# A change to a kernel

A Trainium2 kernel in Tile for eight cores. Each change is traced through the code before it is run; then its result is given, and at the end why.

## The inputs

From the reference program:

~~~python
kernel_name = 'mk_xattn_ffn_d1_seqx_r8_bac557'
~~~

The reference program's inputs, by name, type and shape, before any split over the cores:

~~~text
x: bfloat16 [16, 56, 512]
ctx_4096: bfloat16 [16, 1500, 512]
L0_xattn_Wq: bfloat16 [512, 512]
L0_xattn_bq: bfloat16 [512]
L0_xattn_Wk: bfloat16 [512, 512]
L0_xattn_bk: bfloat16 [512]
L0_ffn_gate_w: bfloat16 [16, 512]
L0_ffn_bias: bfloat16 [16]
L0_ffn_Wg: bfloat16 [16, 256, 512]
L0_ffn_Wu: bfloat16 [16, 256, 512]
L0_ffn_Wd: bfloat16 [16, 512, 256]
L0_ffn_Sg: bfloat16 [256, 512]
L0_ffn_Su: bfloat16 [256, 512]
L0_ffn_Sd: bfloat16 [512, 256]
~~~

## The kernel

This version passes the check below.

~~~python
from concourse import bass, mybir
BF = mybir.dt.bfloat16
F32 = mybir.dt.float32
I32 = mybir.dt.int32
ACTF = mybir.ActivationFunctionType
ALU = mybir.AluOpType
AX = mybir.AxisListType
ENG = mybir.EngineType
GROUP = [list(range(8))]
SHARD = ("core_a", "core_b", "hbm")
T = 56
NT = 12
FULL = 11
REST = 92
EPS = 1e-5
def input_shard_spec():
    return {
        "x": (SHARD, None, None),
        "ctx_4096": (SHARD, None, None),
        "L0_ffn_Wg": (SHARD, None, None),
        "L0_ffn_Wu": (SHARD, None, None),
        "L0_ffn_Wd": (SHARD, None, None),
    }
def kernel(tc, ins, outs):
    nc = tc.nc
    out = outs[0]
    x, ctx = ins["x"], ins["ctx_4096"]
    Wq, bq, Wk = ins["L0_xattn_Wq"], ins["L0_xattn_bq"], ins["L0_xattn_Wk"]
    gw, gb = ins["L0_ffn_gate_w"], ins["L0_ffn_bias"]
    Wg, Wu, Wd = ins["L0_ffn_Wg"], ins["L0_ffn_Wu"], ins["L0_ffn_Wd"]
    Sg, Su, Sd = ins["L0_ffn_Sg"], ins["L0_ffn_Su"], ins["L0_ffn_Sd"]
    with tc.sbuf_pool(name="sb", bufs=1) as sb, tc.sbuf_pool(name="wk", bufs=3) as wk, \
            tc.psum_pool(name="ptr", bufs=4) as ptr, tc.psum_pool(name="ps", bufs=2) as pS, \
            tc.psum_pool(name="pc", bufs=2) as pC:
        def st(shape, dt, name):
            return sb.tile(shape, dt, name=name)
        def bank(pool, name, dt=F32):
            return pool.tile([128, 512 if dt == F32 else 1024], dt, name=name, tag="t")
        xall = [st([128, 8, 4, T], BF, f"xall{b}") for b in range(2)]
        cwall = [st([128, 8, T], BF, f"cwall{b}") for b in range(2)]
        recv0 = st([128, 8, 4, T], BF, "recv0")
        recv1 = [st([128, 8, 2, T], BF, f"recv1{h}") for h in range(2)]
        gat0 = st([T, 8, 512], BF, "gat0")
        gat1 = [st([T, 8, 256], BF, f"gat1{h}") for h in range(2)]
        nc.scalar.preload_act_table_set("natural_log_exp_and_others")
        epst = st([128, 1], F32, "epst")
        onesb = st([128, 128], BF, "onesb")
        meanb = st([128, 128], BF, "meanb")
        ident = st([128, 128], BF, "ident")
        hot = st([128, 16, 128], BF, "hot")
        diag = [st([128, T], BF, f"diag{b}") for b in range(2)]
        scx = [st([T, 20], F32, f"scx{b}") for b in range(2)]
        nc.vector.memset(onesb[:], 1.0)
        nc.vector.memset(epst[:], EPS)
        nc.gpsimd.affine_select(out=ident[:], in_=onesb[:], pattern=[[-1, 128]], compare_op=ALU.is_equal, fill=0.0, base=0, channel_multiplier=1)
        nc.vector.memset(meanb[:], 1.0 / 512)
        nc.gpsimd.memset(hot[:], 1.0)
        for b in range(2):
            nc.vector.memset(diag[b][:], 0.0)
            nc.vector.memset(cwall[b][:], 0.0)
            nc.vector.memset(scx[b][:], 1e30)
        nc.gpsimd.affine_select(out=hot[:], in_=hot[:], pattern=[[-1, 16], [0, 128]], compare_op=ALU.is_equal, fill=0.0, base=0, channel_multiplier=1)
        sel = st([128, 2, 128], BF, "sel")
        pid = nc.gpsimd.partition_id()
        nc.gpsimd.tensor_copy(sel[:], hot[:, bass.ds(pid * 2, 2), :])
        xs = st([112, 512], BF, "xs")
        nc.sync.dma_start(out=xs[:], in_=x[:, :, :].rearrange("b t d -> (b t) d"))
        wq = st([128, 4, 512], BF, "wq")
        nc.sync.dma_start(out=wq[:], in_=Wq[:, :].rearrange("(k p) d -> p k d", p=128))
        wkk = st([128, 4, 512], BF, "wkk")
        nc.sync.dma_start(out=wkk[:], in_=Wk[:, :].rearrange("(k p) d -> p k d", p=128))
        cx = []
        for b in range(2):
            c = st([128, NT, 512], BF, f"cx{b}")
            main = ctx[b, 0:FULL * 128, :].rearrange("(p i) d -> p i d", i=FULL)
            r0 = FULL * 128
            for lo, hi in ((0, 3), (3, 5), (5, 7), (7, 9), (9, 11)):
                nc.sync.dma_start(out=c[:, lo + 1:hi + 1, :], in_=main[:, lo:hi, :])
                if lo == 0:
                    nc.sync.dma_start(out=c[0:80, 0, :], in_=ctx[b, r0:r0 + 80, :])
                    nc.sync.dma_start(out=c[80:92, 0, :], in_=ctx[b, r0 + 80:r0 + 92, :])
            cx.append(c)
        bqT = st([128, 4], BF, "bqT")
        nc.scalar.dma_start(out=bqT[:], in_=bq[:].rearrange("(k p) -> p k", p=128))
        gws = st([16, 512], BF, "gws")
        nc.scalar.dma_start(out=gws[:], in_=gw[:, :])
        gbb = st([T, 16], BF, "gbb")
        nc.scalar.dma_start(out=gbb[:], in_=gb[:].rearrange("(o e) -> o e", o=1).to_broadcast((T, 16)))
        wraw = {}
        for e in range(2):
            for nm, w in (("g", Wg), ("u", Wu)):
                t = st([128, 2, 512], BF, f"w{nm}{e}")
                nc.sync.dma_start(out=t[:], in_=w[e].rearrange("(i p) h -> p i h", p=128))
                wraw[nm, e] = t
        for e in range(2):
            t = st([128, 4, 256], BF, f"wd{e}")
            nc.sync.dma_start(out=t[:], in_=Wd[e].rearrange("(k p) i -> p k i", p=128))
            wraw["d", e] = t
        for nm, w in (("g", Sg), ("u", Su)):
            t = st([128, 2, 512], BF, f"s{nm}")
            nc.sync.dma_start(out=t[:], in_=w[:, :].rearrange("(i p) h -> p i h", p=128))
            wraw[nm, 2] = t
        t = st([128, 4, 256], BF, "sd")
        nc.sync.dma_start(out=t[:], in_=Sd[:, :].rearrange("(k p) i -> p k i", p=128))
        wraw["d", 2] = t
        flip = [0]
        def evac(dst, src, on=None):
            flip[0] ^= 1
            if on == "v" or on is None and flip[0]:
                nc.vector.tensor_copy(dst, src)
            else:
                nc.scalar.copy(dst, src)
        def transposes(dst, srcs, rows=128, on=None):
            ps = bank(ptr, "tr", BF)
            v = ps[:, 0:len(srcs) * rows].rearrange("p (n r) -> p n r", r=rows)
            for i, s in enumerate(srcs):
                nc.tensor.transpose(v[:, i, :], s, ident[0:rows, 0:rows])
            evac(dst, v, on)
        with tc.collective(replica_groups=GROUP, sems=10, shared_outs=[
                xall[0][:], xall[1][:], cwall[0][0:16], cwall[1][0:16], recv0[:], recv1[0][:], recv1[1][:], gat0[:], gat1[0][:], gat1[1][:]]) as cc, \
                tc.manual_schedule(engines={ENG.PE, ENG.Activation, ENG.DVE}):
            sems = list(cc.sems)
            bs = st([112, 6], F32, "bs1")
            mv = st([112, 2], F32, "mv1")
            nc.vector.bn_stats(bs[:], xs[:])
            nc.vector.bn_aggr(mv[:], bs[:])
            rs = st([112, 1], F32, "rs1")
            nc.scalar.activation(rs[:], mv[:, 1:2], ACTF.Ln, bias=epst[0:112])
            nc.scalar.activation(rs[:], rs[:], ACTF.Exp, scale=-0.5)
            xn = st([112, 512], BF, "xn1")
            nc.vector.tensor_scalar(xn[:], xs[:], mv[:, 0:1], rs[:], ALU.subtract, ALU.mult)
            scr = bank(pC, "scr")
            def warm(n):
                for _ in range(n):
                    nc.tensor.matmul(scr[:], onesb[:], onesb[:].unsqueeze(1).to_broadcast((128, 4, 128)), start=True, stop=True)
            warm(5)
            warm(4)
            xnT = st([128, 4, 112], BF, "xnT1")
            transposes(xnT[:], [xn[:, k * 128:(k + 1) * 128] for k in range(4)], 112, "v")
            wqT = st([128, 4, 512], BF, "wqT")
            for d in range(4):
                transposes(wqT[:, :, d * 128:(d + 1) * 128], [wq[:, d, k * 128:(k + 1) * 128] for k in range(4)], on="vs"[d % 2])
            cT = [st([128, NT, 4, 128], BF, f"cT{b}") for b in range(2)]
            rows = [REST] + [128] * FULL
            def ctx_tile(b, j, on):
                r = rows[j]
                ps = bank(ptr, "tr", BF)
                v = ps[:, 0:512].rearrange("p (k r) -> p k r", k=4)
                for k in range(4):
                    nc.tensor.transpose(v[:, k, 0:r], cx[b][0:r, j, k * 128:(k + 1) * 128], ident[0:r, 0:r])
                evac(cT[b][:, j, :, 0:r], v[:, :, 0:r], on)
            def project(dst, w, src, scale=None):
                for h in range(2):
                    P = bank(pC, "pq")
                    for d in (2 * h, 2 * h + 1):
                        o = P[:, (d % 2) * 112:(d % 2 + 1) * 112]
                        for k in range(4):
                            nc.tensor.matmul(o, w[:, k, d * 128:(d + 1) * 128], src[:, k, :], start=(k == 0), stop=(k == 3))
                    v = P[:, 0:224].rearrange("p (k t) -> p k t", k=2)
                    o = dst[:, 2 * h:2 * h + 2]
                    if scale is None:
                        nc.vector.tensor_tensor(o, v, bqT[:, 2 * h:2 * h + 2].unsqueeze(2).to_broadcast((128, 2, 112)), ALU.add)
                    elif h == 0:
                        nc.vector.tensor_scalar(o, v, scale, None, ALU.mult)
                    else:
                        nc.scalar.activation(o, v, ACTF.Copy, scale=scale)
            qT = st([128, 4, 112], BF, "qT")
            project(qT, wqT, xnT)
            ctx_tile(0, 1, "v")
            ctx_tile(0, 2, "s")
            ctx_tile(0, 3, "v")
            q2 = st([128, 4, 112], BF, "q2")
            project(q2, wkk, qT, 512.0 ** -0.5)
            S = {}
            pm = [[st([128, T], BF, f"pm{b}{h}") for h in range(2)] for b in range(2)]
            def score(b, *js):
                for j in js:
                    h = j // 6
                    first = j in (1, 6)
                    if first:
                        S[b, h] = bank(pS, f"S{b}{h}")
                    o = (j % 6) * T
                    for k in range(4):
                        nc.tensor.matmul(S[b, h][0:rows[j], o:o + T], cT[b][:, j, k, 0:rows[j]], q2[:, k, b * T:(b + 1) * T],
                                         start=(first and k == 0), stop=False, skip_group_check=True)
            def tile_max(b, h, lo, hi, dst):
                nc.vector.tensor_reduce(dst[:], S[b, h][:, lo * T:hi * T].rearrange("p (i t) -> p t i", t=T), AX.X, ALU.max)
            def max_first(b):
                tile_max(b, 0, 1, 6, pm[b][0])
                nc.vector.tensor_tensor(pm[b][0][0:REST], pm[b][0][0:REST], S[b, 0][0:REST, 0:T], ALU.max)
            def max_rest(b):
                tile_max(b, 1, 0, 6, pm[b][1])
                nc.vector.tensor_tensor(pm[b][0][:], pm[b][0][:], pm[b][1][:], ALU.max)
            def max_second(b):
                tile_max(b, 1, 0, 4, pm[b][1])
                nc.vector.tensor_tensor(pm[b][0][:], pm[b][0][:], pm[b][1][:], ALU.max)
            def max_third(b):
                tile_max(b, 1, 4, 6, pm[b][1])
                nc.vector.tensor_tensor(pm[b][0][:], pm[b][0][:], pm[b][1][:], ALU.max)
            def row_max(b):
                pt = bank(pC, "pt", BF)
                nc.tensor.transpose(pt[0:T, 0:128], pm[b][0][:], ident[:])
                mx = st([T, 1], F32, f"mx{b}")
                nc.vector.tensor_reduce(mx[:], pt[0:T, 0:128], AX.X, ALU.max)
                nc.vector.tensor_scalar(diag[b][0:T, :], ident[0:T, 0:T], mx[:], -1.0, ALU.mult, ALU.mult)
            at = [st([128, NT, T], BF, f"at{b}") for b in range(2)]
            def exps(b):
                d = diag[b][:].unsqueeze(1)
                S0, S1 = S[b, 0], S[b, 1]
                nc.tensor.matmul(S0[:, T:6 * T], onesb[:], d.to_broadcast((128, 5, T)), start=False, stop=False, skip_group_check=True)
                nc.tensor.matmul(S0[0:REST, 0:T], onesb[:, 0:REST], diag[b][:], start=False, stop=True, skip_group_check=True)
                nc.tensor.matmul(S1[:, 0:6 * T], onesb[:], d.to_broadcast((128, 6, T)), start=False, stop=True, skip_group_check=True)
                nc.scalar.activation(at[b][:, 1:6, :], S0[:, T:6 * T].rearrange("p (i t) -> p i t", t=T), ACTF.Exp)
                nc.scalar.activation(at[b][0:REST, 0, :], S0[0:REST, 0:T], ACTF.Exp)
                return nc.scalar.activation(at[b][:, 6:12, :], S1[:, 0:6 * T].rearrange("p (i t) -> p i t", t=T), ACTF.Exp)
            A = {}
            order = (1, 2, 3, 4, 5, 0, 6, 7, 8, 9, 10, 11)
            x2T = [st([128, 4, T], F32, f"x2T{b}") for b in range(2)]
            xc = [st([128, 4, T], F32, f"xc{b}") for b in range(2)]
            xn2 = [st([128, 4, T], BF, f"xn2{b}") for b in range(2)]
            xlo = [st([128, 4, T], BF, f"xlo{b}") for b in range(2)]
            sq = [st([128, 4, T], BF, f"sq{b}") for b in range(2)]
            rc = [st([128, T], F32, f"rc{b}") for b in range(2)]
            rstd = {}
            def row_sums(b):
                A[b, 0], A[b, 1] = bank(pC, f"A0{b}"), bank(pC, f"A1{b}")
                for j in order:
                    nc.tensor.matmul(A[b, 1][:, 2 * T:3 * T], onesb[0:rows[j], :], at[b][0:rows[j], j, :], start=(j == 1), stop=(j == 11), skip_group_check=True)
            def attend(b, h):
                for dk in range(2):
                    for j in order:
                        c0 = (2 * h + dk) * 128
                        nc.tensor.matmul(A[b, h][:, dk * T:(dk + 1) * T], cx[b][0:rows[j], j, c0:c0 + 128], at[b][0:rows[j], j, :],
                                         start=(dk == 0 and j == 1), stop=(dk == 1 and j == 11), skip_group_check=True)
            def recip(b):
                nc.vector.reciprocal(rc[b][:], A[b, 1][:, 2 * T:3 * T])
            tmp = [st([128, 4, T], F32, f"tmp{b}") for b in range(2)]
            x2b = [st([128, 4, T], BF, f"x2b{b}") for b in range(2)]
            def residual(b, h):
                t = tmp[b][:, 2 * h:2 * h + 2]
                xv = xT[:, 2 * h:2 * h + 2, b * T:(b + 1) * T]
                nc.vector.tensor_tensor(t, A[b, h][:, 0:2 * T].rearrange("p (k t) -> p k t", k=2), rc[b][:].unsqueeze(1).to_broadcast((128, 2, T)), ALU.mult)
                nc.gpsimd.tensor_tensor(x2T[b][:, 2 * h:2 * h + 2], t, xv, ALU.add)
                nc.vector.tensor_tensor(x2b[b][:, 2 * h:2 * h + 2], t, xv, ALU.add)
            def mean_mm(b):
                M = A[b, "m"] = bank(pC, f"M{b}")
                for k in range(4):
                    nc.tensor.matmul(M[:, 0:T], meanb[:], x2b[b][:, k, :], start=(k == 0), stop=(k == 3))
            def center(b):
                for h in range(2):
                    o = xc[b][:, 2 * h:2 * h + 2]
                    nc.vector.tensor_tensor(o, x2T[b][:, 2 * h:2 * h + 2], A[b, "m"][:, 0:T].unsqueeze(1).to_broadcast((128, 2, T)), ALU.subtract)
                    nc.scalar.activation(sq[b][:, 2 * h:2 * h + 2], o, ACTF.Square)
            def var_mm(b):
                V = A[b, "v"] = bank(pC, f"V{b}")
                for k in range(4):
                    nc.tensor.matmul(V[:, 0:T], meanb[:], sq[b][:, k, :], start=(k == 0), stop=(k == 3))
            def rstd_act(b):
                r = st([128, T], F32, f"r{b}")
                nc.scalar.activation(r[:], A[b, "v"][:, 0:T], ACTF.Ln, bias=epst[:])
                nc.scalar.activation(r[:], r[:], ACTF.Exp, scale=-0.5)
                rstd[b] = r[:].unsqueeze(1).to_broadcast((128, 4, T))
            def rstd_newton(b):
                v = st([128, T], F32, f"v{b}")
                nc.vector.tensor_scalar(v[:], A[b, "v"][:, 0:T], EPS, None, ALU.add)
                y = st([128, T], I32, f"y{b}")
                h = st([128, T], F32, f"h{b}")
                nc.vector.tensor_scalar(y[:], v[:].bitcast(I32), -0.5, float(0x5F3759DF), ALU.mult, ALU.add)
                yf = y[:].bitcast(F32)
                rstd[b] = yf.unsqueeze(1).to_broadcast((128, 4, T))
                def step():
                    nc.vector.tensor_tensor(h[:], yf, yf, ALU.mult)
                    nc.vector.scalar_tensor_tensor(h[:], h[:], -0.5, v[:], ALU.mult, ALU.mult)
                    nc.vector.scalar_tensor_tensor(yf, h[:], 1.5, yf, ALU.add, ALU.mult)
                return step
            def normed(b):
                nc.vector.tensor_tensor(xn2[b][:], xc[b][:], rstd[b], ALU.mult)
                n = cc.remote_dma_broadcast_einops(xall[b][:], xn2[b][:], remote_sem=sems[b], repeat="R p k t -> S p R k t")
                cc.wait_inc(sems[b], n, acquire=[xall[b][:]])
                nc.gpsimd.tensor_tensor(xc[b][:], xc[b][:], rstd[b], ALU.mult)
                nc.gpsimd.tensor_tensor(xlo[b][:], xc[b][:], xn2[b][:], ALU.subtract)
            gwT = st([128, 4, 16], BF, "gwT")
            lgs = {}
            def gate_mm(b):
                lg = lgs[b] = bank(pC, f"lg{b}")
                for h, src in enumerate((xn2[b], xlo[b])):
                    for k in range(4):
                        nc.tensor.matmul(lg[0:T, 0:16], src[:, k, :], gwT[:, k, :], start=(h == 0 and k == 0), stop=(h == 1 and k == 3))
            def gate(b):
                lg = lgs[b]
                th = st([T, 16], F32, f"th{b}")
                sc = scx[b]
                nc.scalar.activation(th[:], lg[0:T, 0:16], ACTF.Tanh, scale=0.5)
                nc.vector.tensor_scalar(th[:], th[:], 0.5, 0.5, ALU.mult, ALU.add)
                nc.vector.tensor_tensor(sc[:, 0:16], th[:], gbb[:], ALU.add)
                m8 = st([T, 8], F32, f"m8{b}")
                nc.vector.max(m8[:], sc[:, 0:16])
                nc.vector.memset(m8[:, 4:8], 1e30)
                rep = st([T, 20], F32, f"rep{b}")
                nc.vector.match_replace(rep[:], m8[:], sc[:], 0.0)
                w = st([T, 16], F32, f"w{b}")
                ws = st([T, 1], F32, f"ws{b}")
                nc.vector.scalar_tensor_tensor(w[:], sc[:, 0:16], 1.0, rep[:, 0:16], ALU.mult, ALU.subtract, accum_out=ws[:])
                nc.vector.tensor_scalar(ws[:], ws[:], 1e-20, None, ALU.add)
                nc.vector.reciprocal(ws[:], ws[:])
                cw = st([T, 16], BF, f"cw{b}")
                nc.vector.tensor_scalar(cw[:], w[:], ws[:], None, ALU.mult)
                return cw
            def send_cw(b, cw):
                ps = bank(pS, "cwt", BF)
                nc.tensor.transpose(ps[0:16, 0:T], cw[:], ident[0:T, 0:T])
                cwT = st([16, T], BF, f"cwT{b}")
                nc.vector.tensor_copy(cwT[:], ps[0:16, 0:T])
                n = cc.remote_dma_broadcast_einops(cwall[b][0:16], cwT[:], remote_sem=sems[2 + b], repeat="R p t -> S p R t")
                cc.wait_inc(sems[2 + b], n, acquire=[cwall[b][0:16]])
            wT = {}
            todo = []
            for e in range(3):
                for nm in ("g", "u"):
                    wT[nm, e] = st([128, 4, 256], BF, f"w{nm}T{e}")
                wT["d", e] = st([128, 2, 512], BF, f"wdT{e}")
            def w_in(on, nm, e, i):
                transposes(wT[nm, e][:, :, i * 128:(i + 1) * 128], [wraw[nm, e][:, i, k * 128:(k + 1) * 128] for k in range(4)], on=on)
            def w_out(on, e, i):
                transposes(wT["d", e][:, i, :].rearrange("p (k r) -> p k r", k=4), [wraw["d", e][:, k, i * 128:(i + 1) * 128] for k in range(4)], on=on)
            for e in range(2):
                for nm in ("g", "u"):
                    for i in range(2):
                        todo.append((w_in, (nm, e, i)))
            for e in range(2):
                for i in range(2):
                    todo.append((w_out, (e, i)))
            for nm in ("g", "u"):
                for i in range(2):
                    todo.append((w_in, (nm, 2, i)))
            for i in range(2):
                todo.append((w_out, (2, i)))
            def fill(n, on):
                for c in range(n):
                    f, a = todo.pop(0)
                    f(on[c % len(on)], *a)
            cwB = {}
            def spread_cw(b):
                for e in range(2):
                    P = bank(pS, "cwp")
                    nc.tensor.matmul(P[:, 0:448], sel[:, e, :], cwall[b][:].rearrange("p r t -> p (r t)"), start=True, stop=True)
                    t = wk.tile([128, 448], BF, name="cwB", tag=f"cwB{e}")
                    nc.scalar.activation(t[:], P[:, 0:448], ACTF.Copy, scale=0.5)
                    cwB[b, e] = t
            z = [st([128, 4, 448], BF, f"z{b}") for b in range(2)]
            pend = {}
            def up_mm(nm, b, e, i):
                P = bank(ptr, nm.upper())
                for k in range(4):
                    nc.tensor.matmul(P[:, 0:448], wT[nm, e][:, k, i * 128:(i + 1) * 128], xall[b][:, :, k, :], start=(k == 0), stop=(k == 3))
                return P
            def unit_g(b, e, i):
                G = up_mm("g", b, e, i)
                s = wk.tile([128, 448], F32, name="s", tag="s")
                nc.scalar.activation(s[:], G[:, 0:448], ACTF.Tanh, scale=0.5)
                pend[b, e, i] = [G, None, s]
            def unit_u(b, e, i):
                pend[b, e, i][1] = up_mm("u", b, e, i)
            def unit_mm(b, e, i):
                unit_g(b, e, i)
                unit_u(b, e, i)
            def unit_gu(b, e, i):
                G, U, s = pend[b, e, i]
                t = wk.tile([128, 448], BF, name="t", tag="tt", bufs=4)
                a = wk.tile([128, 448], BF, name="a", tag="ta", bufs=2)
                nc.vector.scalar_tensor_tensor(a[:], s[:], 1.0, G[:, 0:448], ALU.add, ALU.mult)
                nc.vector.tensor_tensor(t[:], U[:, 0:448], a[:], ALU.mult)
                pend[b, e, i] = t
            def unit_cw(b, e, i):
                nc.vector.tensor_tensor(z[b][:, e * 2 + i, :], pend[b, e, i][:], cwB[b, e][:], ALU.mult)
            def down(b, k, dst):
                D = bank(pS, "D")
                for j in range(4):
                    nc.tensor.matmul(D[:, 0:448], wT["d", j // 2][:, j % 2, k * 128:(k + 1) * 128], z[b][:, j, :], start=(j == 0), stop=(j == 3))
                evac(dst, D[:, 0:448].rearrange("p (r t) -> p r t", t=T))
            zs = [st([128, 2, T], BF, f"zs{b}") for b in range(2)]
            def shared(b):
                P = bank(pC, "sh")
                for j, nm in enumerate(("g", "u")):
                    for i in range(2):
                        o = (j * 2 + i) * T
                        for k in range(4):
                            nc.tensor.matmul(P[:, o:o + T], wT[nm, 2][:, k, i * 128:(i + 1) * 128], xn2[b][:, k, :], start=(j == 0 and i == 0 and k == 0), stop=(j == 1 and i == 1 and k == 3), skip_group_check=True)
                s = st([128, 2 * T], F32, f"shs{b}")
                a = st([128, 2 * T], F32, f"sha{b}")
                nc.scalar.activation(s[:], P[:, 0:2 * T], ACTF.Tanh, scale=0.5)
                nc.vector.scalar_tensor_tensor(a[:], s[:], 1.0, P[:, 0:2 * T], ALU.add, ALU.mult)
                nc.vector.scalar_tensor_tensor(zs[b][:].rearrange("p i t -> p (i t)"), P[:, 2 * T:4 * T], 0.5, a[:], ALU.mult, ALU.mult)
            fo = [st([T, 512], BF, f"fo{b}") for b in range(2)]
            def finish(b, k0, n, src):
                O = bank(pC, "O")
                for k in range(n):
                    for i in range(2):
                        nc.tensor.matmul(O[:, k * T:(k + 1) * T], wT["d", 2][:, i, (k0 + k) * 128:(k0 + k + 1) * 128], zs[b][:, i, :], start=(k == 0 and i == 0), stop=False, skip_group_check=True)
                for r in range(8):
                    nc.tensor.matmul(O[:, 0:n * T], ident[:], src[:, r].rearrange("p k t -> p (k t)"), start=False, stop=(r == 7), skip_group_check=True)
                f = st([128, n, T], BF, f"f{b}{k0}")
                nc.vector.tensor_tensor(f[:], O[:, 0:n * T].rearrange("p (k t) -> p k t", t=T), x2T[b][:, k0:k0 + n, :], ALU.add)
                return f
            def token_major(b, k0, n, f):
                ps = bank(pC, "ot", BF)
                for k in range(n):
                    nc.tensor.transpose(ps[0:T, k * 128:(k + 1) * 128], f[:, k, :], ident[:])
                nc.vector.tensor_copy(fo[b][:, k0 * 128:(k0 + n) * 128], ps[0:T, 0:n * 128])
            def gather(b, lo, dst, s):
                n = dst.shape[2]
                inc = cc.remote_dma_broadcast_einops(dst[:], fo[b][:, lo:lo + n], remote_sem=s, repeat="R p d -> S p R d")
                cc.wait_inc(s, inc, acquire=[dst[:]])
                nc.sync.dma_start(out=out.rearrange("(r b) t d -> b t r d", b=2)[b][:, :, lo:lo + n], in_=dst[:])
            ctx_tile(0, 0, "v")
            ctx_tile(0, 4, "s")
            ctx_tile(0, 5, "v")
            score(0, 1, 2, 3, 0)
            ctx_tile(0, 6, "s")
            ctx_tile(0, 7, "v")
            score(0, 4, 5)
            ctx_tile(0, 8, "v")
            ctx_tile(0, 9, "s")
            max_first(0)
            score(0, 6, 7)
            ctx_tile(0, 10, "v")
            ctx_tile(0, 11, "s")
            score(0, 8, 9)
            max_second(0)
            score(0, 10, 11)
            max_third(0)
            xT = st([128, 4, 112], BF, "xT")
            transposes(xT[:], [xs[:, k * 128:(k + 1) * 128] for k in range(4)], 112, "s")
            ctx_tile(1, 1, "s")
            row_max(0)
            ctx_tile(1, 2, "s")
            exps(0)
            ctx_tile(1, 3, "v")
            ctx_tile(1, 0, "v")
            row_sums(0)
            attend(0, 0)
            recip(0)
            ctx_tile(1, 4, "s")
            attend(0, 1)
            residual(0, 0)
            residual(0, 1)
            ctx_tile(1, 5, "s")
            score(1, 1, 2, 3, 0)
            mean_mm(0)
            center(0)
            ctx_tile(1, 6, "s")
            ctx_tile(1, 7, "v")
            score(1, 4, 5)
            var_mm(0)
            rstd_act(0)
            ctx_tile(1, 8, "v")
            nc.scalar.preload_act_table_set("exp_and_others")
            transposes(gwT[:], [gws[:, k * 128:(k + 1) * 128] for k in range(4)], 16, "s")
            normed(0)
            ctx_tile(1, 9, "v")
            score(1, 6, 7)
            ctx_tile(1, 10, "v")
            ctx_tile(1, 11, "v")
            score(1, 8, 9)
            fill(2, "s")
            score(1, 10, 11)
            max_first(1)
            max_rest(1)
            fill(2, "s")
            gate_mm(0)
            row_max(1)
            fill(4, "s")
            exps(1)
            cw = gate(0)
            unit_g(0, 0, 0)
            row_sums(1)
            attend(1, 0)
            recip(1)
            send_cw(0, cw)
            residual(1, 0)
            attend(1, 1)
            residual(1, 1)
            unit_u(0, 0, 0)
            mean_mm(1)
            unit_gu(0, 0, 0)
            center(1)
            unit_g(0, 0, 1)
            var_mm(1)
            step = rstd_newton(1)
            unit_u(0, 0, 1)
            step()
            spread_cw(0)
            unit_gu(0, 0, 1)
            step()
            unit_cw(0, 0, 0)
            unit_mm(0, 1, 0)
            step()
            unit_cw(0, 0, 1)
            normed(1)
            unit_gu(0, 1, 0)
            fill(4, "s")
            unit_mm(0, 1, 1)
            unit_cw(0, 1, 0)
            unit_gu(0, 1, 1)
            gate_mm(1)
            cw = gate(1)
            unit_cw(0, 1, 1)
            part0 = st([128, 4, 8, T], BF, "part0")
            fill(6, "s")
            for k in range(4):
                down(0, k, part0[:, k])
                if k == 1:
                    send_cw(1, cw)
            n = cc.remote_dma_broadcast_einops(recv0[:], part0[:], remote_sem=sems[4], rearrange="R p k S t -> S p R k t")
            cc.wait_inc(sems[4], n, acquire=[recv0[:]])
            shared(0)
            for e in range(2):
                for i in range(2):
                    unit_mm(1, e, i)
                    unit_gu(1, e, i)
                    if (e, i) == (0, 0):
                        spread_cw(1)
                    unit_cw(1, e, i)
                    if (e, i) == (1, 0):
                        f = finish(0, 0, 4, recv0)
            token_major(0, 0, 4, f)
            gather(0, 0, gat0, sems[7])
            part1 = [st([128, 2, 8, T], BF, f"part1{h}") for h in range(2)]
            for h in range(2):
                for k in range(2):
                    down(1, 2 * h + k, part1[h][:, k])
                n = cc.remote_dma_broadcast_einops(recv1[h][:], part1[h][:], remote_sem=sems[5 + h], rearrange="R p k S t -> S p R k t")
                cc.wait_inc(sems[5 + h], n, acquire=[recv1[h][:]])
            shared(1)
            for h in range(2):
                f = finish(1, 2 * h, 2, recv1[h])
                token_major(1, 2 * h, 2, f)
                gather(1, h * 256, gat1[h], sems[8 + h])
~~~

## The check

Each version is built for the chip and then run in the instruction-level simulator with its race detector on. The run must end, and the outputs must be finite and agree with the reference within bounds. A version can fail by a data race, a semaphore race, a deadlock, NaN or inf, wrong values, a read of memory that it has not written, or a refusal by the build. The simulator fills memory that was never written with NaN and refuses most reads of bytes that still belong to an earlier tile. Tile gives a tile its slot at its first write; tiles of one tag take their slots in the order in which the code first writes them, while other ready work may be reordered; a deadlock over slots is found when the kernel is built.

## Change 1, to the kernel above

~~~diff
--- before.py
+++ after.py
@@ -13,6 +13,7 @@
 FULL = 11
 REST = 92
 EPS = 1e-5
+SPLIT = (40, 16)
 def input_shard_spec():
     return {
         "x": (SHARD, None, None),
@@ -39,9 +40,9 @@
         xall = [st([128, 8, 4, T], BF, f"xall{b}") for b in range(2)]
         cwall = [st([128, 8, T], BF, f"cwall{b}") for b in range(2)]
         recv0 = st([128, 8, 4, T], BF, "recv0")
-        recv1 = [st([128, 8, 2, T], BF, f"recv1{h}") for h in range(2)]
+        recv1 = [st([128, 8, 4, n], BF, f"recv1{h}") for h, n in enumerate(SPLIT)]
         gat0 = st([T, 8, 512], BF, "gat0")
-        gat1 = [st([T, 8, 256], BF, f"gat1{h}") for h in range(2)]
+        gat1 = [st([n, 8, 512], BF, f"gat1{h}") for h, n in enumerate(SPLIT)]
         nc.scalar.preload_act_table_set("natural_log_exp_and_others")
         epst = st([128, 1], F32, "epst")
         onesb = st([128, 128], BF, "onesb")
@@ -364,20 +365,26 @@
             def unit_mm(b, e, i):
                 unit_g(b, e, i)
                 unit_u(b, e, i)
-            def unit_gu(b, e, i):
+            def unit_a(b, e, i):
                 G, U, s = pend[b, e, i]
-                t = wk.tile([128, 448], BF, name="t", tag="tt", bufs=4)
                 a = wk.tile([128, 448], BF, name="a", tag="ta", bufs=2)
                 nc.vector.scalar_tensor_tensor(a[:], s[:], 1.0, G[:, 0:448], ALU.add, ALU.mult)
+                pend[b, e, i][2] = a
+            def unit_t(b, e, i):
+                G, U, a = pend[b, e, i]
+                t = wk.tile([128, 448], BF, name="t", tag="tt", bufs=4)
                 nc.vector.tensor_tensor(t[:], U[:, 0:448], a[:], ALU.mult)
                 pend[b, e, i] = t
+            def unit_gu(b, e, i):
+                unit_a(b, e, i)
+                unit_t(b, e, i)
             def unit_cw(b, e, i):
                 nc.vector.tensor_tensor(z[b][:, e * 2 + i, :], pend[b, e, i][:], cwB[b, e][:], ALU.mult)
-            def down(b, k, dst):
-                D = bank(pS, "D")
+            def down(b, k, dst, on):
+                D = bank(ptr, "D")
                 for j in range(4):
                     nc.tensor.matmul(D[:, 0:448], wT["d", j // 2][:, j % 2, k * 128:(k + 1) * 128], z[b][:, j, :], start=(j == 0), stop=(j == 3))
-                evac(dst, D[:, 0:448].rearrange("p (r t) -> p r t", t=T))
+                evac(dst, D[:, 0:448].rearrange("p (r t) -> p r t", t=T), on)
             zs = [st([128, 2, T], BF, f"zs{b}") for b in range(2)]
             def shared(b):
                 P = bank(pC, "sh")
@@ -391,27 +398,28 @@
                 nc.scalar.activation(s[:], P[:, 0:2 * T], ACTF.Tanh, scale=0.5)
                 nc.vector.scalar_tensor_tensor(a[:], s[:], 1.0, P[:, 0:2 * T], ALU.add, ALU.mult)
                 nc.vector.scalar_tensor_tensor(zs[b][:].rearrange("p i t -> p (i t)"), P[:, 2 * T:4 * T], 0.5, a[:], ALU.mult, ALU.mult)
-            fo = [st([T, 512], BF, f"fo{b}") for b in range(2)]
-            def finish(b, k0, n, src):
+            def finish(b, t0, n, src):
                 O = bank(pC, "O")
-                for k in range(n):
+                for k in range(4):
                     for i in range(2):
-                        nc.tensor.matmul(O[:, k * T:(k + 1) * T], wT["d", 2][:, i, (k0 + k) * 128:(k0 + k + 1) * 128], zs[b][:, i, :], start=(k == 0 and i == 0), stop=False, skip_group_check=True)
+                        nc.tensor.matmul(O[:, k * n:(k + 1) * n], wT["d", 2][:, i, k * 128:(k + 1) * 128], zs[b][:, i, t0:t0 + n], start=(k == 0 and i == 0), stop=False, skip_group_check=True)
                 for r in range(8):
-                    nc.tensor.matmul(O[:, 0:n * T], ident[:], src[:, r].rearrange("p k t -> p (k t)"), start=False, stop=(r == 7), skip_group_check=True)
-                f = st([128, n, T], BF, f"f{b}{k0}")
-                nc.vector.tensor_tensor(f[:], O[:, 0:n * T].rearrange("p (k t) -> p k t", t=T), x2T[b][:, k0:k0 + n, :], ALU.add)
+                    nc.tensor.matmul(O[:, 0:4 * n], ident[:], src[:, r].rearrange("p k t -> p (k t)"), start=False, stop=(r == 7), skip_group_check=True)
+                f = st([128, 4, n], BF, f"f{b}{t0}")
+                nc.vector.tensor_tensor(f[:], O[:, 0:4 * n].rearrange("p (k t) -> p k t", t=n), x2T[b][:, :, t0:t0 + n], ALU.add)
                 return f
-            def token_major(b, k0, n, f):
+            def token_major(b, t0, n, f):
                 ps = bank(pC, "ot", BF)
-                for k in range(n):
-                    nc.tensor.transpose(ps[0:T, k * 128:(k + 1) * 128], f[:, k, :], ident[:])
-                nc.vector.tensor_copy(fo[b][:, k0 * 128:(k0 + n) * 128], ps[0:T, 0:n * 128])
-            def gather(b, lo, dst, s):
-                n = dst.shape[2]
-                inc = cc.remote_dma_broadcast_einops(dst[:], fo[b][:, lo:lo + n], remote_sem=s, repeat="R p d -> S p R d")
+                for k in range(4):
+                    nc.tensor.transpose(ps[0:n, k * 128:(k + 1) * 128], f[:, k, :], ident[:])
+                fo = st([n, 512], BF, f"fo{b}{t0}")
+                nc.vector.tensor_copy(fo[:], ps[0:n, 0:512])
+                return fo
+            def gather(b, t0, fo, dst, s):
+                n = dst.shape[0]
+                inc = cc.remote_dma_broadcast_einops(dst[:], fo[:], remote_sem=s, repeat="R p d -> S p R d")
                 cc.wait_inc(s, inc, acquire=[dst[:]])
-                nc.sync.dma_start(out=out.rearrange("(r b) t d -> b t r d", b=2)[b][:, :, lo:lo + n], in_=dst[:])
+                nc.sync.dma_start(out=out.rearrange("(r b) t d -> b t r d", b=2)[b][t0:t0 + n], in_=dst[:])
             ctx_tile(0, 0, "v")
             ctx_tile(0, 4, "s")
             ctx_tile(0, 5, "v")
@@ -466,73 +474,97 @@
             score(1, 10, 11)
             max_first(1)
             max_rest(1)
-            fill(2, "s")
             gate_mm(0)
+            fill(1, "v")
             row_max(1)
-            fill(4, "s")
+            fill(2, "vs")
             exps(1)
-            cw = gate(0)
+            fill(2, "v")
             unit_g(0, 0, 0)
             row_sums(1)
+            recip(1)
             attend(1, 0)
-            recip(1)
-            send_cw(0, cw)
             residual(1, 0)
             attend(1, 1)
             residual(1, 1)
             unit_u(0, 0, 0)
+            unit_a(0, 0, 0)
             mean_mm(1)
-            unit_gu(0, 0, 0)
             center(1)
             unit_g(0, 0, 1)
+            unit_t(0, 0, 0)
             var_mm(1)
+            cw = gate(0)
             step = rstd_newton(1)
             unit_u(0, 0, 1)
+            unit_a(0, 0, 1)
             step()
+            send_cw(0, cw)
+            unit_t(0, 0, 1)
+            step()
+            fill(1, "s")
+            unit_g(0, 1, 0)
+            step()
+            normed(1)
+            unit_a(0, 1, 0)
+            unit_u(0, 1, 0)
+            unit_t(0, 1, 0)
             spread_cw(0)
-            unit_gu(0, 0, 1)
-            step()
             unit_cw(0, 0, 0)
-            unit_mm(0, 1, 0)
-            step()
             unit_cw(0, 0, 1)
-            normed(1)
-            unit_gu(0, 1, 0)
-            fill(4, "s")
-            unit_mm(0, 1, 1)
+            unit_g(0, 1, 1)
+            fill(2, "s")
             unit_cw(0, 1, 0)
-            unit_gu(0, 1, 1)
+            unit_a(0, 1, 1)
+            unit_u(0, 1, 1)
+            unit_t(0, 1, 1)
+            unit_cw(0, 1, 1)
+            fill(2, "s")
             gate_mm(1)
             cw = gate(1)
-            unit_cw(0, 1, 1)
             part0 = st([128, 4, 8, T], BF, "part0")
-            fill(6, "s")
             for k in range(4):
-                down(0, k, part0[:, k])
-                if k == 1:
-                    send_cw(1, cw)
+                fill(1, "s")
+                down(0, k, part0[:, k], "vs"[k % 2])
             n = cc.remote_dma_broadcast_einops(recv0[:], part0[:], remote_sem=sems[4], rearrange="R p k S t -> S p R k t")
             cc.wait_inc(sems[4], n, acquire=[recv0[:]])
+            fill(2, "s")
+            send_cw(1, cw)
+            unit_mm(1, 0, 0)
+            unit_gu(1, 0, 0)
             shared(0)
-            for e in range(2):
-                for i in range(2):
-                    unit_mm(1, e, i)
-                    unit_gu(1, e, i)
-                    if (e, i) == (0, 0):
-                        spread_cw(1)
-                    unit_cw(1, e, i)
-                    if (e, i) == (1, 0):
-                        f = finish(0, 0, 4, recv0)
-            token_major(0, 0, 4, f)
-            gather(0, 0, gat0, sems[7])
-            part1 = [st([128, 2, 8, T], BF, f"part1{h}") for h in range(2)]
-            for h in range(2):
-                for k in range(2):
-                    down(1, 2 * h + k, part1[h][:, k])
-                n = cc.remote_dma_broadcast_einops(recv1[h][:], part1[h][:], remote_sem=sems[5 + h], rearrange="R p k S t -> S p R k t")
+            unit_mm(1, 0, 1)
+            spread_cw(1)
+            unit_cw(1, 0, 0)
+            unit_gu(1, 0, 1)
+            unit_cw(1, 0, 1)
+            f = finish(0, 0, T, recv0)
+            unit_mm(1, 1, 0)
+            unit_gu(1, 1, 0)
+            unit_cw(1, 1, 0)
+            fo = token_major(0, 0, T, f)
+            gather(0, 0, fo, gat0, sems[7])
+            unit_mm(1, 1, 1)
+            unit_gu(1, 1, 1)
+            unit_cw(1, 1, 1)
+            t0 = 0
+            zv = z[1][:].rearrange("p j (r t) -> p j r t", t=T)
+            for h, m in enumerate(SPLIT):
+                part = st([128, 4, 8, m], BF, f"part1{h}")
+                per = 1 if 16 * m > 512 else 2
+                for k0 in range(0, 4, per):
+                    D = bank(ptr, "D")
+                    for k in range(k0, k0 + per):
+                        for j in range(4):
+                            nc.tensor.matmul(D[:, (k - k0) * 8 * m:(k - k0 + 1) * 8 * m], wT["d", j // 2][:, j % 2, k * 128:(k + 1) * 128], zv[:, j, :, t0:t0 + m], start=(j == 0), stop=(j == 3))
+                    evac(part[:, k0:k0 + per], D[:, 0:per * 8 * m].rearrange("p (k r t) -> p k r t", r=8, t=m), "vs"[(k0 // per) % 2])
+                n = cc.remote_dma_broadcast_einops(recv1[h][:], part[:], remote_sem=sems[5 + h], rearrange="R p k S t -> S p R k t")
                 cc.wait_inc(sems[5 + h], n, acquire=[recv1[h][:]])
+                t0 += m
             shared(1)
-            for h in range(2):
-                f = finish(1, 2 * h, 2, recv1[h])
-                token_major(1, 2 * h, 2, f)
-                gather(1, h * 256, gat1[h], sems[8 + h])
+            t0 = 0
+            for h, m in enumerate(SPLIT):
+                f = finish(1, t0, m, recv1[h])
+                fo = token_major(1, t0, m, f)
+                gather(1, t0, fo, gat1[h], sems[8 + h])
+                t0 += m
~~~

### Trace

1. The hunks, in order.
 - `SPLIT = (40, 16)`: a new constant.
 - `recv1` becomes [128,8,4,40] and [128,8,4,16]; `gat1` becomes [40,8,512] and [16,8,512]. Both stay in `shared_outs`.
 - `unit_gu` splits into `unit_a` (G, s, tag `ta`) and `unit_t` (U, a, tag `tt`). `down` takes its bank from `ptr` instead of `pS` and names its evacuating engine.
 - `finish`, `token_major` and `gather` go by tokens `t0:t0+n` over all four k. `fo` becomes one tile per call.
 - The main sequence: fills are redistributed; `gate(0)`, `send_cw(0, cw)`, `recip(1)`, `spread_cw(0)` and `normed(1)` move; `send_cw(1, cw)` comes after the first reduce; the last down projection is unrolled with token pieces of 40 and 16.

2. Shapes of the token split. h=0: m=40, 16*40=640 > 512, so `per`=1, k0=0,1,2,3, and D holds columns 0:320. h=1: m=16, 256 ≤ 512, so `per`=2, k0=0,2, and D holds 0:128 and 128:256. Does the second k's `start=True` in the same bank spoil the first? The Trainium skill's PSUM page says such a start clears the bank's bits and leaves its data. The first group has had its j=3 matmul by then and receives no further addition, so its sums stand. `t0` goes 0, 40, 56. This closes.

3. `finish` with n=40: O columns 0:160, one `start` at k=0, i=0; the later k find clear bits and overwrite, then eight identity matmuls add `src[:, r]`, which is 4*40=160 wide. With n=56 the width is 224 and with n=16 it is 64. `f` is [128,4,n] and `x2T[b][:, :, t0:t0+n]` matches. `token_major` transposes [128,n] to n partitions and 512 bf16 columns, and `fo` is [n,512]. `gather` writes `[b][t0:t0+n]`, shaped [n,8,512], from `dst` [n,8,512]. The shapes agree.

4. Fills: are weights transposed before use, and does `todo` last? The queue has 8+4+4+2=18 entries. The new calls take 2 (kept, before `score(1, 10, 11)`), 1, 2, 2 = 7; then 1 = 8; 2 = 10; 2 = 12; four singles = 16; 2 = 18. `unit_g(0, 0, 0)` after 7 needs entry 1. `unit_u(0, 0, 1)` needs entry 4. `unit_g(0, 1, 1)` needs entry 6 and `unit_u(0, 1, 1)` entry 8; both are done. `down(0, 0, ...)` needs entries 9 to 12, taken before `gate_mm(1)`. `shared(0)` needs 13 to 16 and `finish` 17 and 18. Nothing is read ahead of its writer.

5. SBUF tags. `s` has 3 slots: each is read by its `unit_a` before a third is opened. `ta` has 2: each `a` dies at its `unit_t`. `tt` has 4: t(0,0,0), t(0,0,1) and t(0,1,0) live together until `unit_cw`, so three. All fit. `gat1` grows by 8 KiB and `fo` by one 1 KiB tile; the total by rough addition is near 185 KiB against about 208, so no sum is due.

6. PSUM pool `ptr`, 4 banks. At `unit_u(0, 0, 0)` G and U of (0,0,0) live. `unit_a` reads G, then `unit_g(0, 0, 1)` opens a bank, then `unit_t` reads U. The maximum is three. `down` opens one bank at a time beside fill's `tr`. This holds.

7. PSUM pool `pS`, 2 banks. S[1,0] and S[1,1] are last read by the activations of `exps(1)`; `cwt` from `send_cw(0)` comes later, then two `cwp`. With D gone from this pool, fewer tiles use it. This holds.

8. PSUM pool `pC`, 2 banks, all under tag "t". Here the move of `gate(0)` counts, since it is the only reader of the bank opened in `gate_mm(0)` by `lg = lgs[b] = bank(pC, f"lg{b}")`. Walking by hand:
 - `gate_mm(0)`: lg0 takes a slot (M0 and V0 were last read in `center(0)` and `rstd_act(0)`).
 - `row_max(1)`: pt takes the second; it is last read there by `tensor_reduce`, so it frees.
 - `row_sums(1)`: the first write is to `A[b, 1][:, 2 * T:3 * T]`, so A11 takes that slot. `recip(1)` reads it, but it stays needed: `attend(1, 1)` writes it and `residual(1, 1)` reads it.
 - `attend(1, 0)`: the first write to A10 needs a third slot. Live tiles are lg0 and A11.

9. Can either be released before A10's first write? A11 is not: its remaining matmuls, in `attend(1, 1)`, stand behind `attend(1, 0)` on the PE. lg0 is released by `nc.scalar.activation(th[:], lg[0:T, 0:16], ACTF.Tanh, scale=0.5)` in `gate(0)`, now written after `var_mm(1)`. Before it on the Activation engine stand the two `ACTF.Square` of `center(1)`. Each waits for the vector subtraction, which reads `A[b, "m"]`, written by `mean_mm(1)` on the PE after `attend(1, 0)`. The cycle is: PE `attend(1, 0)` → release of lg0 → Activation Tanh of `gate(0)` → Square of `center(1)` → vector subtract → PE `mean_mm(1)` → `attend(1, 0)`.

10. Could the Tanh be taken early, since its input is ready? The block is opened with `tc.manual_schedule(engines={ENG.PE, ENG.Activation, ENG.DVE})`, which names the Activation engine, so its stream is read as kept in written order. Only if that line left Activation free could the Tanh pass the Squares. In the earlier version `cw = gate(0)` stood directly after `exps(1)` and before `row_sums(1)`, so lg0 was gone when A11 and A10 came; live `pC` tiles never exceeded two. The new place removes that.

11. Remaining places. `gate_mm(1)` and `gate(1)` stay adjacent, and `sh`, `O`, `ot` in `pC` are each read soon after writing. `send_cw(1, cw)` precedes `spread_cw(1)`, so the acquired `cwall[1]` is ordered. Semaphores 0 to 9 keep one broadcast each. The operands moved to "v" or "s" read PSUM and write SBUF, legal for both engines.

12. Weighing: shapes, fills, tags and semaphores close. The `pC` count is three live tiles against `bufs=2`, with a cycle through PE, Activation and DVE under the manual order. It does not depend on timing and is met when slots are assigned, before any data moves. The forecast is a slot deadlock found by the build, at the first write of `A0` for b=1.

Verdict before the run: it deadlocks (chance of passing: 6 in 100).

### Result

The version deadlocked.

~~~text
concourse.bass_interp.DeadlockException: Deadlock detected!
Tile A01_766 (needed by I-781, InstMatmult from kernel.py::234) is waiting for a slot of tag 't' of pool 'pc' (bufs=2); all of that tag's slots are held by A11_767, lg0_709.
If the tiles on a line above must be live at the same time, raise bufs= for their tag or give some of them another tag.
Core 0, ins I-782, InstMatmult from kernel.py::234 deadlocked waiting for instruction I-781, InstMatmult from kernel.py::234 to start in instruction I-782
Core 0, ins I-783, InstMatmult from kernel.py::234 deadlocked waiting for instruction I-782, InstMatmult from kernel.py::234 to start in instruction I-783
Core 0, ins I-791, InstMatmult from kernel.py::234 deadlocked waiting for instruction I-790, InstMatmult from kernels/tile_own_d
~~~

## Trying a fix

Steps 8 and 9 found this fault. In the message A01_766 is A[1, 0], which waits while A11_767 and lg0_709 hold both slots of 'pc'. A repair must put the Tanh that frees lg0 before attend(1, 0); issued in gate_mm, it leaves gate(0)'s vector work in its new place.

~~~diff
--- before.py
+++ after.py
@@ -288,9 +288,9 @@
                     for k in range(4):
                         nc.tensor.matmul(lg[0:T, 0:16], src[:, k, :], gwT[:, k, :], start=(h == 0 and k == 0), stop=(h == 1 and k == 3))
+                th = lgs[b] = st([T, 16], F32, f"th{b}")
+                nc.scalar.activation(th[:], lg[0:T, 0:16], ACTF.Tanh, scale=0.5)
             def gate(b):
-                lg = lgs[b]
-                th = st([T, 16], F32, f"th{b}")
+                th = lgs[b]
                 sc = scx[b]
-                nc.scalar.activation(th[:], lg[0:T, 0:16], ACTF.Tanh, scale=0.5)
                 nc.vector.tensor_scalar(th[:], th[:], 0.5, 0.5, ALU.mult, ALU.add)
                 nc.vector.tensor_tensor(sc[:, 0:16], th[:], gbb[:], ALU.add)
~~~

The Tanh now waits only for the gate matmuls, so lg0 is released before A11 and A01 are opened, and live pC tiles stay at two through M1, V1, lg1, sh, O and ot. Tile th0 merely lives longer in its own SBUF space. A second fault could hide in the token split or in SBUF, whose recount comes near 200 KiB against 208; the hand walks of ptr, pS and the fills find none. Chance of passing: 86 in 100.

The patched version passed the check.

The run confirms that the slot deadlock is gone and that the token split passes the check, but not each hunk alone; the patched version was not run on a chip. The patch cures the fault and takes back only the later place of `gate(0)`'s Tanh; the rest of the change stays. "must" is too strong: a Tanh ahead of `center(1)`'s Squares suffices by the code. "waits only for the gate matmuls" omits earlier Activation work, such as the copies of `fill(2, "s")`.

## Why change 1 failed

The rule comes from `tc.psum_pool(name="pc", bufs=2)` and the shared tag `t`: a third tile gets a slot only after the last use, write or read, of an earlier one, and that use may not stand behind work that needs the new tile. Before the change, `cw = gate(0)` stood directly after `exps(1)` and before `row_sums(1)`, so the gate bank was read out before the attention banks were opened.

On a chip. The build stops while the instructions are being ordered, so no program exists and nothing reaches a chip.

The trace in hindsight. Steps 8 to 10 decided it and hold. The message confirms the tiles and the pool; the links of the cycle are read from the code. `A01` in the message is the tile that these steps call A10.

Step 5 is false in "the total by rough addition is near 185 KiB". Adding the printed tiles of 0.4 KiB per partition and more already gives over 192 KiB, still under about 208 KiB; the patched version keeps these tiles and builds.

Step 6 counts one tile too many in "The maximum is three": in the written order `unit_a(0, 0, 0)` has read G before `unit_g(0, 0, 1)` opens its bank, so at most two `ptr` tiles are live. Its conclusion stands.

Step 10 takes from the `tc.manual_schedule` line alone that Activation keeps its written order; the deadlock agrees with that. The token split, the fills and the other pools, closed in steps 2 to 7, pass in the patched version.

To carry over. When a change delays the last reader of a PSUM tile in a pool with shared slots, count the live tiles of that tag at each first write in between, and check whether the delayed reader now stands on its engine behind work that needs the waiting write.
